# A change to a kernel

A Trainium2 kernel in raw Bass. Each change is traced through the code before it is run; then its result is given, and at the end why.

## The inputs

From the reference program:

~~~python
kernel_name = 'mk_rec_standalone_d1_rec_r8_ea7a4e'
_drawn_inputs = setup_inputs
def setup_inputs(seed: int=0):
    np.random.seed(seed)
    _w = jnp.asarray
    def _rec_inputs():
        import jax
        import jax.numpy as jnp
        _rk = jax.random.key(seed)
        r_input = -0.000520686 + 1.00062 * jax.random.normal(jax.random.fold_in(_rk, 1), (512, 64, 16), jnp.float32)
        return r_input
    r_input = _rec_inputs()
    def _L0_rec_setup():
        import jax, jax.numpy as jnp
        import numpy as np
        BATCH, FIELDS, EMBED = (256, 64, 16)
        LAYERS = [128, 128, 128]
        key = jax.random.key(seed)
        ks = jax.random.split(key, 7)
        inp = {'input': jax.random.normal(ks[0], (BATCH, FIELDS, EMBED), dtype=jnp.float32)}
        in_ch = [FIELDS * FIELDS, FIELDS * LAYERS[0], FIELDS * LAYERS[1]]
        for i, (cin, cout) in enumerate(zip(in_ch, LAYERS)):
            scale = 1.0 / np.sqrt(cin)
            inp[f'W{i}'] = jax.random.uniform(ks[1 + 2 * i], (cout, cin), jnp.float32, -scale, scale)
            inp[f'b{i}'] = jax.random.uniform(ks[2 + 2 * i], (cout,), jnp.float32, -scale, scale)
        return inp
    _L0_rec_all = _L0_rec_setup()
    _L0_rec_in = {k: v for k, v in _L0_rec_all.items() if k in ('W0', 'b0', 'W1', 'b1', 'W2', 'b2')}
    del _L0_rec_all
    return {'r_input': r_input, 'L0_rec_W0': _L0_rec_in['W0'], 'L0_rec_b0': _L0_rec_in['b0'], 'L0_rec_W1': _L0_rec_in['W1'], 'L0_rec_b1': _L0_rec_in['b1'], 'L0_rec_W2': _L0_rec_in['W2'], 'L0_rec_b2': _L0_rec_in['b2']}
def setup_inputs(seed=0):
    import zlib
    import numpy as np
    out = dict(_drawn_inputs(seed))
    spreads = {}
    factors = {}
    for name, (base, spread) in spreads.items():
        noise = np.random.default_rng([zlib.crc32(name.encode()), seed]).standard_normal(out[name].shape)
        drawn = base * np.exp(spread * noise) if base else spread * noise
        out[name] = jnp.asarray(drawn.astype(out[name].dtype))
    for name, factor in factors.items():
        out[name] = (out[name] * factor).astype(out[name].dtype)
    return out
~~~

## The kernel

This version passes the check below.

~~~python
from contextlib import ExitStack
import concourse.bass as bass
from concourse import mybir
F32 = mybir.dt.float32
F32R = mybir.dt.float32r
ALU = mybir.AluOpType
ACT = mybir.ActivationFunctionType
AX = mybir.AxisListType
B, F, D = 512, 64, 16
O = 128
P = 128
L = 3
TILE_B = P // D
HALF = P // 2
HALF_B = TILE_B // 2
TILES = 4
GROUP = TILES * P
GROUP_B = TILES * TILE_B
GROUPS = B // GROUP_B
QUARTERS = 4
QG = GROUPS // QUARTERS
QB = B // QUARTERS
ZT = F // 4 + 1
ZLAST = F // 2
ZCOPIES = 3
UPPER_LOWER, LOWER_UPPER = slice(ZLAST, 2 * ZLAST), slice(2 * ZLAST, 3 * ZLAST)
ZSLOTS = 9
CF = 4
CHUNK = CF * O
CHUNKS = F // CF
YB = 4
HELPED = (1, 4, 7, 10, 13)
HN = len(HELPED)
SUMMED = tuple(c for c in range(CHUNKS) if c not in HELPED)
SN = CF * len(SUMMED)
HSLOTS = 3
POOL_STEPS = HN + 1
LAYER2_AT = 12
OWN_AT = 11
GRAM = HALF_B * F
QUARTER_PARTS = 8
QUARTER_AT = [CHUNKS + 2 + k for k in range(QUARTER_PARTS)]
LOWER_AT = 4
SUM_AT = 6
AHEAD_AT = [9 + t * 46 // (ZT - 1) for t in range(ZT)]
LEFT_PARTS_AT = AHEAD_AT[-1] - 5
LEFT_LOWER_AT = AHEAD_AT[-1] - 4
TURN_AT = 30
SPLIT_AT = AHEAD_AT[-1] + 1
LOWER_AFTER = 3
W2_AT = 10
W1_LEAD = 3
W2_LOADED_AT = 13
POOL_PAIRS = 17
PRODUCTS_AT = ((2, 1, 1, 1, 1), (1, 1, 1, 1, 1), (1, 1, 1, 1, 0), (2, 0, 0, 0, 0))
def zslot(t):
    return t % ZSLOTS
def last_in(t, slots):
    return max(range(t % slots, ZT, slots))
def cin_kernel(nc, x, w0, b0, w1, b1, w2, b2, out):
    with ExitStack() as ctx:
        def sb(name, shape, dt=F32):
            return ctx.enter_context(nc.sbuf_tensor(name, shape, dt))
        def ps(name, shape):
            return ctx.enter_context(nc.psum_tensor(name, shape, F32))
        def sem(name):
            return ctx.enter_context(nc.semaphore(name))
        w1h = sb("w1h", [P, CHUNKS, CHUNK], F32R)
        w1l = sb("w1l", [P, CHUNKS, CHUNK], F32R)
        w2t = sb("w2t", [P, F, O])
        gram = sb("gram", [P, F, QB])
        w0t = sb("w0t", [P, ZT - 1, O])
        w0left = sb("w0left", [P, O], F32R)
        z = sb("z", [P, ZSLOTS, GROUP])
        zleft = sb("zleft", [P, GROUP], F32R)
        xg = sb("xg", [P, GROUP])
        x1h = sb("x1h", [P, GROUP], F32R)
        x1l = sb("x1l", [P, GROUP], F32R)
        x0t = sb("x0t", [P, TILES, F])
        bd = sb("bd", [P, 2, GRAM + HALF_B])
        acc = sb("acc", [P, 2, CF, O])
        prod = sb("prod", [P, HSLOTS, CF, O])
        pacc = sb("pacc", [P, CF, O])
        x2 = sb("x2", [P, 2, O])
        ident = sb("ident", [P, P])
        own = sb("own", [P, TILE_B])
        own_half = sb("own_half", [P, HALF_B])
        b0c = sb("b0c", [P, 1])
        b2c = sb("b2c", [P, 1])
        b0d = sb("b0d", [P, 1])
        b2d = sb("b2d", [P, 1])
        b1r = sb("b1r", [P, O])
        sums = sb("sums", [P, L, B])
        sums0, sums1 = sums[:, 0], sums[:, 1]
        sums2_from_1 = sums[:].rearrange("p l b -> p (l b)")[:, 2 * B - QB:]
        w1raw = w2t[:].rearrange("p f o -> p (f o)")
        w2raw = gram[:].rearrange("p f b -> p (f b)")
        w0raw = w2raw[:, 0:F * F]
        w0pair = w2raw[:, F * F:F * F + ZT * P]
        outs = z[:].rearrange("p t n -> p (t n)")[:, 0:(B // P) * L * O].rearrange(
            "p (r n) -> p r n", r=B // P)
        y = [ps(f"y{i}", [P, CHUNK]) for i in range(YB)]
        l0 = ps("l0", [P, GROUP])
        l2p = ps("l2p", [P, 2, CHUNK])
        xt = ps("xt", [P, TILES, F])
        l2 = xt[:].rearrange("p t f -> p (t f)")[:, 0:QB]
        w0_loaded = sem("w0_loaded")
        w1_loaded = sem("w1_loaded")
        w2_loaded = sem("w2_loaded")
        bias_loaded = sem("bias_loaded")
        ones_set = sem("ones_set")
        consts_made = sem("consts_made")
        pair_made = sem("pair_made")
        far_pair_made = sem("far_pair_made")
        bias_made = sem("bias_made")
        prep_made = sem("prep_made")
        wh_made = sem("wh_made")
        w2_turned = sem("w2_turned")
        w2_kept = sem("w2_kept")
        xg_loaded = sem("xg_loaded")
        b_loaded = [sem(f"b_loaded{i}") for i in range(ZSLOTS)]
        z_made = sem("z_made")
        left_made = sem("left_made")
        left_lowered = sem("left_lowered")
        z_used = sem("z_used")
        xt_made = sem("xt_made")
        x0t_made = sem("x0t_made")
        own_made = sem("own_made")
        bd_made = sem("bd_made")
        x1h_made = sem("x1h_made")
        x1l_made = sem("x1l_made")
        l0_used = sem("l0_used")
        y_made = sem("y_made")
        y_used = [sem(f"y_used{i}") for i in range(YB)]
        acc_step = sem("acc_step")
        prod_made = sem("prod_made")
        pool_step = sem("pool_step")
        x2_made = sem("x2_made")
        l2p_made = sem("l2p_made")
        l2p_used = sem("l2p_used")
        l2_made = sem("l2_made")
        l2_used = sem("l2_used")
        sums_made = sem("sums_made")
        turned = sem("turned")
        outs_made = [sem("outs_made0"), sem("outs_made1")]
        stored = sem("stored")
        W0_STEPS = -(-ZT // 4)
        def steps_before(lead):
            steps = [("w0", r, r % YB) for r in range(W0_STEPS)]
            for i in range(CHUNKS + lead):
                if i < CHUNKS:
                    steps.append(("w1", i, i % YB))
                steps += [("l0", t, None) for t in range(ZT) if t * CHUNKS // ZT == i - lead]
            return steps
        PREP, PE_PREP = steps_before(0), steps_before(W1_LEAD)
        def turned_in(steps):
            return sum(what != "l0" for what, _, _ in steps)
        def parted(what, r):
            return what == "w1" or (what, r) == ("w0", W0_STEPS - 1)
        def parted_in(steps):
            return sum(parted(what, r) for what, r, _ in steps)
        def uses(steps, bank):
            return sum(b == bank for _, _, b in steps)
        def weights(of_w1, what, r, bank, rows):
            if what == "w1":
                return of_w1[:, r, :], y[bank][:]
            return w0left[rows, :], y[bank][rows, 0:O]
        def z_rows(t):
            return P if t < ZT - 1 else ZCOPIES * ZLAST
        def tile_added(tile):
            return SN * tile + 2 * SN
        def x2_ready(tile):
            return tile + 3
        def layer2_ready(tile):
            return tile + 3
        def pool_at(tile, step):
            return POOL_STEPS * tile + (POOL_STEPS + 1 + step)
        FIRST, LAST = slice(0, TILES - 1), slice(TILES - 1, TILES)
        def columns(tiles):
            return slice(tiles.start * P, tiles.stop * P)
        def groups(engine, body):
            body(0, "first")
            with engine.Fori(1, GROUPS - 1) as n:
                body(n, "inner")
            body(GROUPS - 1, "last")
        block = ctx.enter_context(nc.Block())
        @block.sync
        def _(sp):
            def front(n, first):
                if first:
                    rows = x[0:GROUP_B]
                else:
                    rows = x[bass.ds(n * GROUP_B, GROUP_B), :, :]
                    sp.wait_ge(z_made, ZT * n)
                    sp.wait_ge(xt_made, n)
                for half in range(2):
                    sp.dma_start(xg[half * F:(half + 1) * F, :].rearrange("f (b d) -> f b d", d=D),
                                 rows.rearrange("b f d -> f b d")).then_inc(xg_loaded, 16)
                sp.wait_ge(xg_loaded, 32 * n + 32)
                for t in range(ZT):
                    if t >= ZSLOTS:
                        sp.wait_ge(z_used, ZT * n + (t - ZSLOTS + 1))
                    elif not first:
                        sp.wait_ge(z_used, ZT * (n - 1) + (last_in(t, ZSLOTS) + 1))
                    shift, slot = 2 * t, zslot(t)
                    if t < ZT - 1:
                        for half in range(2):
                            sp.dma_start(z[half * F:(half + 1) * F, slot, :],
                                         xg[shift + half:shift + half + F, :]).then_inc(b_loaded[slot], 16)
                    else:
                        rows = z_rows(t)
                        sp.dma_start(z[0:rows, slot, :], xg[shift:shift + rows, :]).then_inc(b_loaded[slot], 32)
            front(0, True)
            with sp.Fori(1, GROUPS) as n:
                front(n, False)
            for r in range(B // P):
                sp.wait_ge(outs_made[r % 2], r // 2 + 1)
                sp.dma_start(out[r * P:(r + 1) * P, :], outs[:, r, :]).then_inc(stored, 16)
            sp.wait_ge(stored, 16 * (B // P))
        def pair_weights(tensor_tensor, shifts):
            for s in shifts:
                to = s * F
                whole = F - s if s < F // 2 else ZLAST
                a = w0raw[:, s:s + (whole - 1) * (F + 1) + 1:F + 1]
                b = w0raw[:, s * F:s * F + (whole - 1) * (F + 1) + 1:F + 1]
                for copy in range(1 if s < F // 2 else ZCOPIES):
                    last = tensor_tensor(w0pair[:, to + copy * ZLAST:to + copy * ZLAST + whole], a, b, ALU.add)
                if s < F // 2:
                    r = F - s
                    a = w0raw[:, r * F:r * F + (s - 1) * (F + 1) + 1:F + 1]
                    b = w0raw[:, r:r + (s - 1) * (F + 1) + 1:F + 1]
                    last = tensor_tensor(w0pair[:, to + r:to + F], a, b, ALU.add)
            return last
        @block.gpsimd
        def _(pool):
            pool.sem_inc(pool_step, POOL_STEPS + 1)
            pool.sem_inc(x2_made, 2)
            nc.gpsimd.memset(ident[:], 0.0)
            nc.gpsimd.memset(own[:], 1.0).then_inc(ones_set, 1)
            pool.wait_ge(ones_set, 1)
            nc.gpsimd.affine_select(out=ident[:], in_=ident[:], compare_op=ALU.not_equal, fill=1.0, base=0,
                                    pattern=[[-1, P]], channel_multiplier=1).then_inc(ones_set, 1)
            nc.gpsimd.affine_select(out=own[:], in_=own[:], compare_op=ALU.is_ge, fill=0.0, base=0,
                                    pattern=[[-D, TILE_B]], channel_multiplier=1).then_inc(ones_set, 1)
            pool.wait_ge(ones_set, 3)
            nc.gpsimd.affine_select(out=own[:], in_=own[:], compare_op=ALU.is_ge, fill=0.0, base=D - 1,
                                    pattern=[[D, TILE_B]], channel_multiplier=-1).then_inc(consts_made, 1)
            def product(n, t):
                slot, rows = zslot(t), z_rows(t)
                of_group = len(range(slot, ZT, ZSLOTS))
                pool.wait_ge(b_loaded[slot], 32 * (of_group * n + t // ZSLOTS + 1))
                nc.gpsimd.tensor_tensor(z[0:rows, slot, :], z[0:rows, slot, :], xg[0:rows, :],
                                        ALU.mult).then_inc(z_made, 1)
            def add_products(tile, h):
                pool.wait_ge(prod_made, HN * tile + (HN + h + 1))
                pool.wait_ge(pool_step, pool_at(tile, h - 1))
                if h == 1:
                    pool.wait_ge(x2_made, x2_ready(tile - 1))
                    nc.gpsimd.tensor_tensor(pacc[:], prod[:, 0], prod[:, 1], ALU.add).then_inc(pool_step, 1)
                else:
                    nc.gpsimd.tensor_tensor(pacc[:], pacc[:], prod[:, h % HSLOTS], ALU.add).then_inc(pool_step, 1)
            def combine(tile, slot):
                pool.wait_ge(acc_step, tile_added(tile))
                pool.wait_ge(pool_step, pool_at(tile, HN - 1))
                nc.gpsimd.tensor_tensor(pacc[:], pacc[:], acc[:, slot], ALU.add).then_inc(pool_step, 1)
                pool.wait_ge(pool_step, pool_at(tile, HN))
                nc.gpsimd.tensor_tensor(pacc[:, 0:2], pacc[:, 0:2], pacc[:, 2:4], ALU.add).then_inc(pool_step, 1)
                pool.wait_ge(pool_step, pool_at(tile, HN + 1))
                pool.wait_ge(l2p_made, layer2_ready(tile - 2))
                nc.gpsimd.tensor_tensor(x2[:, slot], pacc[:, 0], pacc[:, 1], ALU.add).then_inc(x2_made, 1)
            def body(n, kind):
                ahead = iter(range(ZT))
                for j in range(TILES):
                    tile = n * TILES + j
                    def products(step):
                        if kind != "last":
                            for _ in range(PRODUCTS_AT[j][step]):
                                product(n + 1, next(ahead))
                    products(0)
                    if kind != "first" or j > 0:
                        combine(tile - 1, (j - 1) % 2)
                    for h in range(1, HN):
                        products(h)
                        add_products(tile, h)
            pool.wait_ge(w0_loaded, 16)
            pair_weights(nc.gpsimd.tensor_tensor, range(POOL_PAIRS, F // 2 + 1)).then_inc(far_pair_made, 1)
            for t in range(ZT):
                product(0, t)
            groups(pool, body)
            combine(GROUPS * TILES - 1, 1)
        @block.scalar
        def _(act):
            act.sem_inc(l2p_used, 1)
            act.sem_inc(l2_used, 1)
            act.sem_inc(prod_made, HN)
            def load(to, of, loaded):
                part = F * O // 8
                for k in range(8):
                    act.dma_start(to[:, k * part:(k + 1) * part], of[:, k * part:(k + 1) * part]).then_inc(loaded, 16)
            act.dma_start(w0raw, w0).then_inc(w0_loaded, 16)
            act.dma_start(b0c[:], b0.rearrange("(p a) -> p a", a=1)).then_inc(bias_loaded, 16)
            act.dma_start(b2c[:], b2.rearrange("(p a) -> p a", a=1)).then_inc(bias_loaded, 16)
            act.dma_start(b1r[:], b1.rearrange("(a o) -> a o", a=1).to_broadcast((P, O))).then_inc(bias_loaded, 16)
            load(w1raw, w1, w1_loaded)
            def left_parts(n):
                t = ZT - 1
                rows = slice(0, z_rows(t))
                act.wait_ge(z_made, ZT * n + t + 1)
                if not isinstance(n, int) or n > 0:
                    act.wait_ge(z_used, ZT * n)
                nc.scalar.copy(zleft[rows, :], z[rows, zslot(t), :]).then_inc(left_made, 1)
            def fields(n, tiles, first):
                act.wait_ge(xt_made, n + 1)
                if not first:
                    act.wait_ge(acc_step, tile_added((n - 1) * TILES + (tiles.stop - 1)))
                    act.wait_ge(prod_made, HN * TILES * n - HN * TILES + HN * (tiles.stop + 1))
                    act.wait_ge(bd_made, TILES * n - TILES + tiles.stop)
                nc.scalar.copy(x0t[:, tiles, :], xt[:, tiles, :]).then_inc(x0t_made, 1)
            def upper(n, tiles, first):
                if tiles == FIRST:
                    act.wait_ge(z_used, ZT * n + ZT)
                else:
                    act.wait_ge(x1l_made, 2 * n + 1)
                    if not first:
                        act.wait_ge(y_made, CHUNKS * TILES * n)
                nc.scalar.activation(x1h[:, columns(tiles)], l0[:, columns(tiles)], ACT.Identity,
                                     bias=b0c[:, 0:1]).then_inc(x1h_made, 1)
            def layer2_out(tile, to):
                act.wait_ge(l2p_made, layer2_ready(tile))
                nc.scalar.copy(gram[:, :, bass.ds(to, TILE_B)].rearrange("p f (k b) -> p f k b", k=2),
                               l2p[:, :, 0:GRAM].rearrange("p k (b f) -> p f k b", f=F))
                nc.scalar.copy(sums1[:, bass.ds(tile * TILE_B, TILE_B)].rearrange("p (k b) -> p k b", k=2),
                               l2p[:, :, GRAM:GRAM + HALF_B]).then_inc(l2p_used, 1)
            def quarter_out(q):
                act.wait_ge(l2_made, q)
                nc.scalar.activation(sums2_from_1[:, bass.ds(q * QB, QB)], l2, ACT.Identity,
                                     bias=b2d[:, 0:1]).then_inc(l2_used, 1)
            def w2_out(c):
                act.wait_ge(w2_turned, c + 1)
                nc.scalar.copy(w2t[:, CF * c:CF * c + CF, :], l2p[:, c % 2, :].rearrange("p (f o) -> p f o", o=O)) \
                    .then_inc(w2_kept, 1)
            def body(n, kind):
                act.wait_ge(x0t_made, 2 * n + 1)
                for e in range(TILES * CHUNKS):
                    j, c = divmod(e, CHUNKS)
                    tile = n * TILES + j
                    if e == 1 and kind != "first":
                        upper(n, LAST, False)
                    if e == 7 and kind != "first":
                        fields(n, LAST, False)
                    if e == CHUNKS * (TILES - 1):
                        act.wait_ge(x0t_made, 2 * n + 2)
                    if c in HELPED:
                        multiply(tile, j, c)
                    if kind == "first" and W2_AT <= e - 1 < W2_AT + CHUNKS:
                        w2_out(e - 1 - W2_AT)
                    if c == LAYER2_AT + 1 and (kind != "first" or j > 0):
                        before = (n * TILES + (j - 1) + QG * TILES) % (QG * TILES) if kind != "first" else j - 1
                        layer2_out(tile - 1, before * TILE_B)
                    if e == QUARTER_AT[-1] + 1 and kind == "inner":
                        with act.If_eq(act.to_reg(n % QG), 0):
                            quarter_out(n // QG)
                    if e == LEFT_PARTS_AT and kind != "last":
                        left_parts(n + 1)
                    if e == SPLIT_AT and kind != "last":
                        upper(n + 1, FIRST, False)
                        fields(n + 1, FIRST, False)
            def multiply(tile, j, c):
                h = HELPED.index(c)
                act.wait_ge(y_made, CHUNKS * tile + c + 1)
                before = h - HSLOTS if h >= HSLOTS else max(range(h, HN, HSLOTS))
                act.wait_ge(pool_step, pool_at(tile, max(before, 1) - (POOL_STEPS if h < HSLOTS else 0)))
                for k in range(CF):
                    f = CF * c + k
                    last = nc.scalar.activation(prod[:, h % HSLOTS, k, :], y[c % YB][:, k * O:(k + 1) * O],
                                                ACT.Copy, scale=x0t[:, j, f:f + 1])
                last.then_inc(prod_made, 1)
            act.wait_ge(bias_loaded, 48)
            for k, (what, r, bank) in enumerate(PREP):
                if what == "l0":
                    if r == ZT - 1:
                        left_parts(0)
                    continue
                if (what, r) == ("w1", W2_LOADED_AT):
                    load(w2raw, w2, w2_loaded)
                act.wait_ge(prep_made, turned_in(PREP[:k]) + 1)
                if not parted(what, r):
                    nc.scalar.copy(w0t[:, 4 * r:4 * r + 4, :],
                                   y[bank][:].rearrange("p (t o) -> p t o", o=O)).then_inc(y_used[bank], 1)
                    continue
                part, of = weights(w1h, what, r, bank, slice(0, z_rows(ZT - 1)))
                nc.scalar.copy(part, of).then_inc(wh_made, 1)
            for tiles in (FIRST, LAST):
                fields(0, tiles, True)
                upper(0, tiles, True)
            act.wait_ge(bias_made, 1)
            groups(act, body)
            layer2_out(GROUPS * TILES - 1, (QG * TILES - 1) * TILE_B)
            quarter_out(QUARTERS)
            for r in range(0, B // P, 2):
                act.wait_ge(turned, r + 1)
                nc.scalar.copy(outs[:, r, :], y[r][:, 0:L * O]).then_inc(outs_made[0], 1)
        @block.vector
        def _(dve):
            dve.sem_inc(acc_step, SN)
            dve.wait_ge(w0_loaded, 16)
            nc.vector.tensor_copy(w0pair[:, 0:F], w0raw[:, 0:F * F:F + 1])
            for r in range(W0_STEPS):
                shifts = range(max(8 * r, 1), min(8 * r + 8, POOL_PAIRS))
                if shifts:
                    pair_weights(nc.vector.tensor_tensor, shifts).then_inc(pair_made, 1)
            dve.wait_ge(bias_loaded, 48)
            nc.vector.tensor_scalar(b0d[:], b0c[:], float(D), None, ALU.mult)
            nc.vector.tensor_scalar(b2d[:], b2c[:], float(D), None, ALU.mult).then_inc(bias_made, 1)
            def left_lower(n):
                dve.wait_ge(left_made, n + 1)
                part = zleft[LOWER_UPPER, :]
                nc.vector.tensor_tensor(part, z[LOWER_UPPER, zslot(ZT - 1), :], part.bitcast(F32),
                                        ALU.subtract).then_inc(left_lowered, 1)
            def own_rows(tile, j):
                dve.wait_ge(l2p_made, layer2_ready(tile - 2))
                dve.wait_ge(own_made, 1)
                shape = [P, HALF_B, F]
                nc.vector.tensor_tensor(bd[:, j % 2, 0:GRAM].rearrange("p (b f) -> p b f", f=F),
                                        x0t[:, j, :].unsqueeze(1).to_broadcast(shape),
                                        own_half[:].unsqueeze(2).to_broadcast(shape), ALU.mult).then_inc(bd_made, 1)
            def lower(n, tiles):
                dve.wait_ge(x1h_made, 2 * n + (1 if tiles == FIRST else 2))
                cols = columns(tiles)
                nc.vector.scalar_tensor_tensor(out=x1l[:, cols], in0=l0[:, cols], scalar=b0c[:, 0:1],
                                               in1=x1h[:, cols].bitcast(F32), op0=ALU.add,
                                               op1=ALU.subtract).then_inc(x1l_made, 1)
            def sum_elements(n):
                to = sums0[:, bass.ds(n * GROUP_B, GROUP_B)]
                nc.vector.tensor_reduce(to, l0[:].rearrange("p (b d) -> p b d", d=D), AX.X,
                                        ALU.add).then_inc(l0_used, 1)
            def add_fields(tile, j, c):
                m = SUMMED.index(c)
                if m == 0:
                    dve.wait_ge(x2_made, x2_ready(tile - 2))
                dve.wait_ge(y_made, CHUNKS * tile + c + 1)
                for k in range(CF):
                    f = CF * c + k
                    to, of = acc[:, j % 2, k, :], y[c % YB][:, k * O:(k + 1) * O]
                    if m > 0 and k % 2 == 0:
                        dve.wait_ge(acc_step, SN * tile + (SN + CF * (m - 1) + k + 2))
                    if m == 0 and k > 0:
                        ins = nc.vector.tensor_scalar(to, of, x0t[:, j, f:f + 1], None, ALU.mult)
                    else:
                        ins = nc.vector.scalar_tensor_tensor(out=to, in0=of, scalar=x0t[:, j, f:f + 1],
                                                             in1=b1r[:] if m == 0 else to,
                                                             op0=ALU.mult, op1=ALU.add)
                    ins.then_inc(acc_step, 1)
            def body(n, kind):
                dve.wait_ge(x0t_made, 2 * n + 1)
                for e in range(TILES * CHUNKS):
                    j, c = divmod(e, CHUNKS)
                    if e == LOWER_AT and kind != "first":
                        lower(n, LAST)
                    if e == SUM_AT and kind != "first":
                        sum_elements(n)
                    if e == CHUNKS * (TILES - 1):
                        dve.wait_ge(x0t_made, 2 * n + 2)
                    if c in SUMMED:
                        add_fields(n * TILES + j, j, c)
                    if c == OWN_AT:
                        own_rows(n * TILES + j, j)
                    if e == LEFT_LOWER_AT and kind != "last":
                        left_lower(n + 1)
                    if e == SPLIT_AT + LOWER_AFTER and kind != "last":
                        lower(n + 1, FIRST)
            dve.wait_ge(consts_made, 1)
            for slot in range(2):
                nc.vector.tensor_tensor(bd[:, slot, GRAM:GRAM + HALF_B], own[:, 0:HALF_B], own[:, HALF_B:TILE_B], ALU.add)
            nc.vector.tensor_tensor(own_half[:], own[:, 0:HALF_B], own[:, HALF_B:TILE_B], ALU.add).then_inc(own_made, 1)
            for k, (what, r, bank) in enumerate(PREP):
                if what == "l0":
                    if r == ZT - 1:
                        left_lower(0)
                    continue
                if not parted(what, r):
                    continue
                dve.wait_ge(wh_made, parted_in(PREP[:k]) + 1)
                part, of = weights(w1l, what, r, bank, UPPER_LOWER)
                whole, _ = weights(w1h, what, r, bank, UPPER_LOWER)
                nc.vector.tensor_tensor(part, of, whole.bitcast(F32), ALU.subtract).then_inc(y_used[bank], 1)
            lower(0, FIRST)
            lower(0, LAST)
            sum_elements(0)
            groups(dve, body)
            dve.wait_ge(l0_used, GROUPS)
            nc.vector.tensor_scalar(sums0, sums0, b0d[:, 0:1], None, ALU.add).then_inc(sums_made, 1)
            for r in range(1, B // P, 2):
                dve.wait_ge(turned, r + 1)
                nc.vector.tensor_copy(outs[:, r, :], y[r][:, 0:L * O]).then_inc(outs_made[1], 1)
        @block.tensor
        def _(pe):
            pe.sem_inc(l2p_made, 2)
            def by_parts(to, xh, xl, wh, wl, first, last, x_stationary):
                for k, (a, b) in enumerate(((xh, wh), (xh, wl), (xl, wh))):
                    stationary, moving = (a, b) if x_stationary else (b, a)
                    ins = nc.tensor.matmul(to, stationary, moving, start=(first and k == 0), stop=(last and k == 2))
                return ins
            def layer0(n, t):
                rows, slot = z_rows(t), zslot(t)
                if t == ZT - 1:
                    pe.wait_ge(left_lowered, n + 1)
                    nc.tensor.matmul(l0[:], w0left[0:rows, :], zleft[0:rows, :], start=False,
                                     stop=True).then_inc(z_used, 1)
                    return
                pe.wait_ge(z_made, ZT * n + t + 1)
                nc.tensor.matmul(l0[:], w0t[:, t, :], z[:, slot, :], start=(t == 0), stop=False).then_inc(z_used, 1)
            def turn_fields():
                for j in range(TILES):
                    last = nc.tensor.transpose(xt[:, j, :], xg[0:F, j * P:(j + 1) * P], ident[0:F, 0:F])
                last.then_inc(xt_made, 1)
            def turn_w2(c):
                if c >= 2:
                    pe.wait_ge(w2_kept, c - 1)
                for k in range(CF):
                    last = nc.tensor.transpose(l2p[:, c % 2, k * O:(k + 1) * O],
                                               w2raw.rearrange("o (h f) -> o f h", f=F)[:, CF * c + k, :], ident[:])
                last.then_inc(w2_turned, 1)
            def quarter(q, part, fields_kept):
                if part == 0:
                    pe.wait_ge(l2p_used, q * (QG * TILES) + 1)
                    pe.wait_ge(x0t_made, fields_kept)
                each = F // QUARTER_PARTS
                for f in range(part * each, (part + 1) * each):
                    last = nc.tensor.matmul(l2, w2t[:, f, :], gram[:, f, :], start=(f == 0), stop=(f == F - 1))
                if part == QUARTER_PARTS - 1:
                    last.then_inc(l2_made, 1)
            def layer2(tile, slot):
                pe.wait_ge(x2_made, x2_ready(tile))
                pe.wait_ge(bd_made, tile + 1)
                pe.wait_ge(l2p_used, tile + 1)
                for k in range(2):
                    half = slice(k * HALF, (k + 1) * HALF)
                    last = nc.tensor.matmul(l2p[:, k, 0:GRAM + HALF_B], x2[half, slot], bd[half, slot, :],
                                            start=True, stop=True)
                last.then_inc(l2p_made, 1)
            def chunk(tile, j, c):
                before, late = (c - YB) % CHUNKS, c < YB
                if before in HELPED:
                    value = HN * tile + (HN + HELPED.index(before) + 1) - (HN if late else 0)
                    pe.wait_ge(prod_made, value)
                else:
                    value = SN * tile + (SN + CF * SUMMED.index(before) + CF) - (SN if late else 0)
                    pe.wait_ge(acc_step, value)
                cols = slice(j * P, (j + 1) * P)
                by_parts(y[c % YB][:], x1h[:, cols], x1l[:, cols], w1h[:, c, :], w1l[:, c, :],
                         True, True, True).then_inc(y_made, 1)
            pe.wait_ge(consts_made, 1)
            for k, (what, r, bank) in enumerate(PE_PREP):
                if what == "w0":
                    pe.wait_ge(pair_made, min(r, (POOL_PAIRS - 1) // 8) + 1)
                    if 8 * r + 8 > POOL_PAIRS:
                        pe.wait_ge(far_pair_made, 1)
                if what == "l0":
                    if r % 4 == 0:
                        pe.wait_ge(y_used[(r // 4) % YB], uses(PE_PREP[:r // 4 + 1], (r // 4) % YB))
                    layer0(0, r)
                    continue
                if (what, r) == ("w1", 0):
                    pe.wait_ge(w1_loaded, 16 * 8)
                if uses(PE_PREP[:k], bank):
                    pe.wait_ge(y_used[bank], uses(PE_PREP[:k], bank))
                if what == "w0":
                    for t in range(4 * r, min(4 * r + 4, ZT)):
                        rows = z_rows(t)
                        last = nc.tensor.transpose(y[bank][0:rows, (t % 4) * O:(t % 4 + 1) * O],
                                                   w0pair[:, t * P:t * P + rows], ident[:])
                else:
                    raw = w1raw.rearrange("o (h f) -> o f h", f=F)
                    for k4 in range(CF):
                        last = nc.tensor.transpose(y[bank][:, k4 * O:(k4 + 1) * O], raw[:, CF * r + k4, :], ident[:])
                last.then_inc(prep_made, 1)
            turn_fields()
            for i in range(YB):
                pe.wait_ge(y_used[i], uses(PE_PREP, i))
            def body(n, kind):
                for e in range(TILES * CHUNKS):
                    j, c = divmod(e, CHUNKS)
                    tile = n * TILES + j
                    if c == 0 and j in (0, TILES - 1):
                        pe.wait_ge(x1h_made, 2 * n + (2 if j else 1))
                        pe.wait_ge(x1l_made, 2 * n + (2 if j else 1))
                    if e == TURN_AT and kind != "last":
                        pe.wait_ge(x0t_made, 2 * n + 2)
                        pe.wait_ge(l2_used, (n // QG if kind == "inner" else 0) + 1)
                    chunk(tile, j, c)
                    if kind == "first" and W2_AT <= e < W2_AT + CHUNKS:
                        if e == W2_AT:
                            pe.wait_ge(w2_loaded, 16 * 8)
                        turn_w2(e - W2_AT)
                    if c == LAYER2_AT and (kind != "first" or j > 0):
                        if kind == "first" and j == 1:
                            pe.wait_ge(w2_kept, CHUNKS)
                        layer2(tile - 1, (j - 1) % 2)
                    if e in QUARTER_AT and kind == "inner":
                        with pe.If_eq(pe.to_reg(n % QG), 0):
                            quarter(n // QG, QUARTER_AT.index(e), 2 * n + 2)
                    if kind != "last":
                        if e == AHEAD_AT[0]:
                            pe.wait_ge(l0_used, n + 1)
                        if e in AHEAD_AT:
                            layer0(n + 1, AHEAD_AT.index(e))
                        if e == TURN_AT:
                            turn_fields()
            groups(pe, body)
            layer2(GROUPS * TILES - 1, 1)
            for part in range(QUARTER_PARTS):
                quarter(QUARTERS, part, 2 * GROUPS)
            pe.wait_ge(sums_made, 1)
            pe.wait_ge(l2_used, QUARTERS + 1)
            for r in range(B // P):
                for k in range(L):
                    last = nc.tensor.transpose(y[r][:, k * O:(k + 1) * O], sums[:, k, r * P:(r + 1) * P], ident[:])
                last.then_inc(turned, 1)
_INS = ["r_input", "L0_rec_W0", "L0_rec_b0", "L0_rec_W1", "L0_rec_b1", "L0_rec_W2", "L0_rec_b2"]
_OUTS = [((B, L * O), "float32")]
def kernel(**inputs):
    import numpy as _np
    import concourse.bacc as _bacc
    from concourse import mybir as _mybir
    from concourse.bass_utils import run_bass_kernel_spmd as _run
    nc = _bacc.Bacc("TRN2", target_bir_lowering=False, num_devices=1)
    arrays, args = {}, []
    for name in _INS:
        a = _np.ascontiguousarray(inputs[name])
        arrays[f"in_{name}_dram"] = a
        args.append(nc.dram_tensor(f"in_{name}_dram", a.shape, _mybir.dt.from_np(a.dtype), kind="ExternalInput").ap())
    for i, (shape, dtype) in enumerate(_OUTS):
        dt = _mybir.dt.from_np(_np.dtype(dtype))
        args.append(nc.dram_tensor(f"out_{i}_dram", shape, dt, kind="ExternalOutput").ap())
    cin_kernel(nc, *args)
    r = _run(nc, [arrays], core_ids=[0])
    got = tuple(r.results[0][f"out_{i}_dram"] for i in range(len(_OUTS)))
    return got[0]
~~~

## The check

Each version is built for the chip and then run in the instruction-level simulator with its race detector on. The run must end, and the outputs must be finite and agree with the reference within bounds. A version can fail by a data race, a semaphore race, a deadlock, NaN or inf, wrong values, a read of memory that it has not written, or a refusal by the build. The simulator fills memory that was never written with NaN and refuses most reads of bytes that still belong to an earlier tile. The race detector takes semaphore waits and drains, with what follows from them, as order. Queue order serves between TensorE's matmuls and transposes, except in the row-tile case below; on another engine it does not order a compute instruction's write after an earlier compute instruction's read, whatever the distance. It also counts as data races, when nothing orders them, two engines on one PSUM bank and 32-partition quadrant, reads included; two matmuls from different row tiles of one tiling mode into one bank and quadrant; and two Pool instructions in which different Q7 cores both read or both write the same 16 partitions, the cores being counted from each operand's start partition. A wait on an engine's compute instruction covers its earlier compute instructions. Most reads of SBUF or PSUM bytes last written under another tensor's name are refused, padding included.

## Change 1, to the kernel above

~~~diff
--- before.py
+++ after.py
@@ -41,18 +41,18 @@
 QUARTER_PARTS = 8
 QUARTER_AT = [CHUNKS + 2 + k for k in range(QUARTER_PARTS)]
 LOWER_AT = 4
-SUM_AT = 6
-AHEAD_AT = [9 + t * 46 // (ZT - 1) for t in range(ZT)]
-LEFT_PARTS_AT = AHEAD_AT[-1] - 5
-LEFT_LOWER_AT = AHEAD_AT[-1] - 4
+SUM_AT = 0
+AHEAD_AT = [3 + t * 56 // (ZT - 1) for t in range(ZT)]
+LEFT_PARTS_AT = AHEAD_AT[-1] - 4
+LEFT_LOWER_AT = AHEAD_AT[-1] - 3
 TURN_AT = 30
 SPLIT_AT = AHEAD_AT[-1] + 1
-LOWER_AFTER = 3
+LOWER_AFTER = 1
 W2_AT = 10
 W1_LEAD = 3
 W2_LOADED_AT = 13
 POOL_PAIRS = 17
-PRODUCTS_AT = ((2, 1, 1, 1, 1), (1, 1, 1, 1, 1), (1, 1, 1, 1, 0), (2, 0, 0, 0, 0))
+PRODUCTS_AT = ((1, 1, 1, 1, 1), (1, 1, 1, 1, 1), (1, 1, 1, 1, 1), (1, 1, 0, 0, 0))
 def zslot(t):
     return t % ZSLOTS
 def last_in(t, slots):
@@ -76,6 +76,7 @@
         xg = sb("xg", [P, GROUP])
         x1h = sb("x1h", [P, GROUP], F32R)
         x1l = sb("x1l", [P, GROUP], F32R)
+        x1last = sb("x1last", [P, P])
         x0t = sb("x0t", [P, TILES, F])
         bd = sb("bd", [P, 2, GRAM + HALF_B])
         acc = sb("acc", [P, 2, CF, O])
@@ -128,6 +129,7 @@
         own_made = sem("own_made")
         bd_made = sem("bd_made")
         x1h_made = sem("x1h_made")
+        x1last_made = sem("x1last_made")
         x1l_made = sem("x1l_made")
         l0_used = sem("l0_used")
         y_made = sem("y_made")
@@ -316,15 +318,19 @@
                     act.wait_ge(prod_made, HN * TILES * n - HN * TILES + HN * (tiles.stop + 1))
                     act.wait_ge(bd_made, TILES * n - TILES + tiles.stop)
                 nc.scalar.copy(x0t[:, tiles, :], xt[:, tiles, :]).then_inc(x0t_made, 1)
-            def upper(n, tiles, first):
-                if tiles == FIRST:
-                    act.wait_ge(z_used, ZT * n + ZT)
-                else:
-                    act.wait_ge(x1l_made, 2 * n + 1)
-                    if not first:
-                        act.wait_ge(y_made, CHUNKS * TILES * n)
-                nc.scalar.activation(x1h[:, columns(tiles)], l0[:, columns(tiles)], ACT.Identity,
+            def upper_first(n):
+                act.wait_ge(z_used, ZT * n + ZT)
+                nc.scalar.activation(x1h[:, columns(FIRST)], l0[:, columns(FIRST)], ACT.Identity,
                                      bias=b0c[:, 0:1]).then_inc(x1h_made, 1)
+            def keep_last(n):
+                act.wait_ge(x1l_made, 2 * n)
+                nc.scalar.activation(x1last[:], l0[:, columns(LAST)], ACT.Identity,
+                                     bias=b0c[:, 0:1]).then_inc(x1last_made, 1)
+            def upper_last(n, first):
+                act.wait_ge(x1last_made, n + 1)
+                if not first:
+                    act.wait_ge(y_made, CHUNKS * TILES * n)
+                nc.scalar.copy(x1h[:, columns(LAST)], x1last[:]).then_inc(x1h_made, 1)
             def layer2_out(tile, to):
                 act.wait_ge(l2p_made, layer2_ready(tile))
                 nc.scalar.copy(gram[:, :, bass.ds(to, TILE_B)].rearrange("p f (k b) -> p f k b", k=2),
@@ -345,7 +351,7 @@
                     j, c = divmod(e, CHUNKS)
                     tile = n * TILES + j
                     if e == 1 and kind != "first":
-                        upper(n, LAST, False)
+                        upper_last(n, False)
                     if e == 7 and kind != "first":
                         fields(n, LAST, False)
                     if e == CHUNKS * (TILES - 1):
@@ -363,7 +369,8 @@
                     if e == LEFT_PARTS_AT and kind != "last":
                         left_parts(n + 1)
                     if e == SPLIT_AT and kind != "last":
-                        upper(n + 1, FIRST, False)
+                        upper_first(n + 1)
+                        keep_last(n + 1)
                         fields(n + 1, FIRST, False)
             def multiply(tile, j, c):
                 h = HELPED.index(c)
@@ -390,9 +397,11 @@
                     continue
                 part, of = weights(w1h, what, r, bank, slice(0, z_rows(ZT - 1)))
                 nc.scalar.copy(part, of).then_inc(wh_made, 1)
-            for tiles in (FIRST, LAST):
-                fields(0, tiles, True)
-                upper(0, tiles, True)
+            fields(0, FIRST, True)
+            upper_first(0)
+            fields(0, LAST, True)
+            keep_last(0)
+            upper_last(0, True)
             act.wait_ge(bias_made, 1)
             groups(act, body)
             layer2_out(GROUPS * TILES - 1, (QG * TILES - 1) * TILE_B)
@@ -424,13 +433,19 @@
                 nc.vector.tensor_tensor(bd[:, j % 2, 0:GRAM].rearrange("p (b f) -> p b f", f=F),
                                         x0t[:, j, :].unsqueeze(1).to_broadcast(shape),
                                         own_half[:].unsqueeze(2).to_broadcast(shape), ALU.mult).then_inc(bd_made, 1)
-            def lower(n, tiles):
-                dve.wait_ge(x1h_made, 2 * n + (1 if tiles == FIRST else 2))
-                cols = columns(tiles)
+            def lower_first(n):
+                dve.wait_ge(x1h_made, 2 * n + 1)
+                cols = columns(FIRST)
                 nc.vector.scalar_tensor_tensor(out=x1l[:, cols], in0=l0[:, cols], scalar=b0c[:, 0:1],
                                                in1=x1h[:, cols].bitcast(F32), op0=ALU.add,
                                                op1=ALU.subtract).then_inc(x1l_made, 1)
+            def lower_last(n):
+                dve.wait_ge(x1h_made, 2 * n + 2)
+                cols = columns(LAST)
+                nc.vector.tensor_tensor(x1l[:, cols], x1last[:], x1h[:, cols].bitcast(F32),
+                                        ALU.subtract).then_inc(x1l_made, 1)
             def sum_elements(n):
+                dve.wait_ge(x1last_made, n + 1)
                 to = sums0[:, bass.ds(n * GROUP_B, GROUP_B)]
                 nc.vector.tensor_reduce(to, l0[:].rearrange("p (b d) -> p b d", d=D), AX.X,
                                         ALU.add).then_inc(l0_used, 1)
@@ -456,7 +471,7 @@
                 for e in range(TILES * CHUNKS):
                     j, c = divmod(e, CHUNKS)
                     if e == LOWER_AT and kind != "first":
-                        lower(n, LAST)
+                        lower_last(n)
                     if e == SUM_AT and kind != "first":
                         sum_elements(n)
                     if e == CHUNKS * (TILES - 1):
@@ -468,7 +483,7 @@
                     if e == LEFT_LOWER_AT and kind != "last":
                         left_lower(n + 1)
                     if e == SPLIT_AT + LOWER_AFTER and kind != "last":
-                        lower(n + 1, FIRST)
+                        lower_first(n + 1)
             dve.wait_ge(consts_made, 1)
             for slot in range(2):
                 nc.vector.tensor_tensor(bd[:, slot, GRAM:GRAM + HALF_B], own[:, 0:HALF_B], own[:, HALF_B:TILE_B], ALU.add)
@@ -484,8 +499,8 @@
                 part, of = weights(w1l, what, r, bank, UPPER_LOWER)
                 whole, _ = weights(w1h, what, r, bank, UPPER_LOWER)
                 nc.vector.tensor_tensor(part, of, whole.bitcast(F32), ALU.subtract).then_inc(y_used[bank], 1)
-            lower(0, FIRST)
-            lower(0, LAST)
+            lower_first(0)
+            lower_last(0)
             sum_elements(0)
             groups(dve, body)
             dve.wait_ge(l0_used, GROUPS)
~~~

### Trace

1. Hunks in order.
- Constants: `SUM_AT` 6→0; `AHEAD_AT` from 9..55 to 3..59; `LEFT_PARTS_AT` 55, `LEFT_LOWER_AT` 56, `SPLIT_AT` 60, `LOWER_AFTER` 1 (lower at e=61); `PRODUCTS_AT` redistributed.
- New SBUF tensor `x1last` [128,128] fp32; new semaphore `x1last_made`.
- ScalarE: `upper` becomes `upper_first`, `keep_last` (reads PSUM `l0[:, 384:512]`, writes `x1last`), `upper_last` (`x1last` to `x1h`).
- ScalarE body: `upper_last` at e=1; `upper_first(n+1)`, `keep_last(n+1)` at e=60.
- ScalarE prologue: fields, `upper_first(0)`, fields, `keep_last(0)`, `upper_last(0, True)`.
- VectorE: `lower_first` (reads `l0`), `lower_last` (reads `x1last`); `sum_elements` gains a wait on `x1last_made`.
- VectorE body and prologue call the new names.

2. Constants. ZT = 64//4+1 = 17, so `3 + t*56//16` gives 3, 6, 10, 13, 17, 20, 24, 27, 31, 34, 38, 41, 45, 48, 52, 55, 59. There are 17 distinct values, all under 64, so `AHEAD_AT.index(e)` issues each t once. `PRODUCTS_AT` sums to 5+5+5+2 = 17, which matches `range(ZT)`. `x1last` adds 512 bytes per partition, a small growth.

3. Semaphore counts. `x1h_made`: `upper_first(n)` brings it to 2n+1 and `upper_last(n)` to 2n+2, in that order on ScalarE. `x1l_made`: `lower_first(n)` gives 2n+1 and `lower_last(n)` gives 2n+2. `x1last_made` reaches n+1 after `keep_last(n)`. The PE waits `2 * n + (2 if j else 1)` still match these.

4. Who uses `l0`? It is `ps("l0", [P, GROUP])`, 512 fp32 = 2 KiB per partition, one bank over all four quadrants. FIRST is columns 0..383 and LAST is 384..511, both in that bank. The readers are now `upper_first` (ScalarE), `keep_last` (ScalarE), `lower_first` (VectorE) and `sum_elements` (VectorE). The Trainium skill, "PSUM — Partial Sum Buffer", states that two engines on one bank and quadrant collide even when both read and the columns are disjoint. The check counts this as a data race. Each ScalarE/VectorE pair therefore needs a semaphore order.

5. The old chain. `lower(n, FIRST)` waited for `x1h_made` 2n+1. `upper(n, LAST)` waited `act.wait_ge(x1l_made, 2 * n + 1)`, that is, for `lower(n, FIRST)`. `lower(n, LAST)` waited for 2n+2. The reads alternated strictly. The hunk removes that `2 * n + 1` wait, and `keep_last` has `act.wait_ge(x1l_made, 2 * n)` in its place.

6. Does `keep_last(0)` stay apart from `lower_first(0)`?
- `upper_first(0)` raises `x1h_made` to 1.
- VectorE passes `dve.wait_ge(x1h_made, 1)` and reads `l0[:, 0:384]`.
- ScalarE runs `fields(0, LAST, True)`, which waits only on `xt_made` ≥ 1 from TensorE's `turn_fields`, with no link to `lower_first`.
- `keep_last(0)` waits `x1l_made` ≥ 0, which is met at once, and reads `l0[:, 384:512]`.
- In the other direction, `lower_first(0)` does not wait on `x1last_made`. Its one wait covers ScalarE up to `upper_first(0)`, which precedes `keep_last(0)`.

No wait orders the two reads either way. Both fall on one bank and all quadrants, so this is a bank conflict in the prologue.

7. The same pair in the loop. In body 0, `keep_last(1)` waits `x1l_made` ≥ 2, met by `lower_last(0)` in the prologue; `lower_first(1)` makes 3. In body 7, `keep_last(8)` waits for 16 while `lower_first(8)` makes 17. In body 14, `keep_last(15)` waits for 30 against 31. ScalarE issues `keep_last` directly after `upper_first` at e=60, and VectorE issues `lower_first` at e=61 on the `upper_first` increment. The conflict recurs in every group.

8. `sum_elements(n)` against ScalarE. `dve.wait_ge(x1last_made, n + 1)` puts it after `keep_last(n)` and so after `upper_first(n)`. That line closes the pair.

9. TensorE overwriting `l0`. At e=3, `pe.wait_ge(l0_used, n + 1)` waits for `sum_elements(n)`. That wait covers the earlier `lower_first(n)` on VectorE and, through step 8, both ScalarE reads. `upper_last` and `lower_last` no longer touch `l0`, so the earlier `SUM_AT` is safe. `keep_last(n)` follows `act.wait_ge(z_used, ZT * n + ZT)` on the same queue, so the last layer-0 matmul has finished before it reads.

10. `x1last`. It is written by `keep_last(0)` before any read. `upper_last(n)` waits `x1last_made` ≥ n+1, a proper same-engine wait. `lower_last(n)` waits `x1h_made` ≥ 2n+2, which follows it. The overwrite by `keep_last(n+1)` waits `x1l_made` ≥ 2n+2, which is `lower_last(n)`, and that in turn waited for `upper_last(n)`. The value `2 * n` thus guards `x1last` correctly but is one short for the bank.

11. `x1h` and `x1l` overwrites.
- `upper_first(n+1)` waits for `z_used` from the matmul at e=59, which covers the chunks of tiles 0..2 (e ≤ 47).
- Its conflict with the read in `lower_first(n)` is covered through `l0_used` and TensorE.
- `upper_last(n)` keeps `y_made` ≥ 64n.
- `lower_last(n)` inherits that order through `x1h_made`.

All four are ordered.

12. Operands. ScalarE reads PSUM fp32 and writes SBUF. `nc.scalar.copy` from fp32 to float32r writes the rounded upper part. `lower_last` has two SBUF inputs, both starting at partition 0. Nothing breaks a stated operand rule.

13. Deadlock from the new timing?
- Pool `product(n+1, 16)` runs at j=3, step 1, after `combine(tile-1)`. That combine needs VectorE through e=47 and `layer2(tile-3)`, issued at e=28. The product also needs slot 7 reloaded after `z_used` for t=7 (e=27).
- ScalarE `left_parts` at e=55 follows `multiply` at c=7, whose `pool_step` wait is for `add_products` h=4 of tile j=2 (`pool_at(tile, -2)`), earlier on Pool than the product.
- TensorE e=3 needs `product(n+1, 0)`, first in the Pool body. Pool reaches it after the prior body's `add_products` h=4, which needs chunk e=61.
- TensorE t=1 at e=6 needs the product after `combine(tile-1)`, which needs only the previous group.
- t=5 at e=20 is at j=1, step 0, after ScalarE c=13. t=9 at e=34 follows h=3 of j=1 (e=26). t=14 at e=52 follows e=42. t=15 at e=55 is at j=3, step 0.
- VectorE e=0 waits for `keep_last(n)`, which needs only `lower_last(n-1)`.

No cycle appears.

14. Weighing. Counts, shapes, first writes and operands close, and no deadlock was found. The one fault is the unordered pair of steps 6 and 7: ScalarE `keep_last` and VectorE `lower_first` both read the `l0` bank. No wait orders them on any schedule, and the pair is first met in the prologue for group 0. The forecast is a data race reported as a PSUM bank conflict.

Verdict before the run: it fails with a data race (chance of passing: 4 in 100).

### Result

The version failed with a data race.

~~~text
PsumBankConflict: PSUM bank conflict (core 0): DVE READ(l0) and the earlier Activation READ(l0) both use PSUM bank 4, partitions 0-31, and nothing orders them: the earlier instruction is Activation instruction #46 and engine DVE is only synchronized with Activation instructions through #44.
Prior Instruction I-852 : ACT Activation wait:S[x1l_made]>=0 out=[dt.float32@x1last_set:[[128, 128], [1, 128]]] in=[dt.float32@l0_set+384:[[512, 128], [1, 128]], dt.float32@b0c_set:[[1, 128], [1, 1]], 1, 0] func=ActivationFunctionType.Identity  update:S[x1last_made]++1
Current Instruction I-1658 : DVE TensorScalarPtr wait:S[x1h_made]>=1 out=[dt.float32r@x1l_set:[[512, 128], [1, 384]]] in=[dt.float32@l0_set:[[512, 128], [1, 384]], dt.float32@b0c_set:[[1, 128], [1, 1]], dt.float32@x1h_set:[[512, 128], [1, 384]]] op0=AluOpType.add reverse0=False op1=AluOpType.subtract reverse1=False apply_transpose=False is_tensor_scalar_addr=False is_scalar_tensor_tensor=True is_tensor_tensor_scan=False negate_second_output=False  update:S[x1l_made]++1
~~~

## Trying a fix

Steps 6 and 7 found it: ScalarE I-852, `keep_last(0)`, waits only `x1l_made` >= 0, while VectorE I-1658, `lower_first(0)`, waits `x1h_made` >= 1. Both read `l0` in bank 4. `keep_last` must count `lower_first(n)`, hence 2n+1, in every group.

~~~diff
--- before.py
+++ after.py
@@ -324,5 +324,5 @@
                                      bias=b0c[:, 0:1]).then_inc(x1h_made, 1)
             def keep_last(n):
-                act.wait_ge(x1l_made, 2 * n)
+                act.wait_ge(x1l_made, 2 * n + 1)
                 nc.scalar.activation(x1last[:], l0[:, columns(LAST)], ACT.Identity,
                                      bias=b0c[:, 0:1]).then_inc(x1last_made, 1)
~~~

`lower_first(n)` makes `x1l_made` 2n+1, so `keep_last(n)` now follows its `l0` read, and `sum_elements(n)` still follows `x1last_made`. The larger count also covers `lower_last(n-1)` and its read of `x1last`. The new risk is a deadlock at e=60, but `lower_first` needs only `upper_first` and chunks through e=60, whose banks are released by earlier work. `lower_last(n)` cannot raise the count before `keep_last(n)`. A fault elsewhere, hidden by the prologue stop, remains a small risk. Chance of passing: 92 in 100.

The patched version passed the check.

The run confirms that the one-line wait removes the conflict and that no deadlock or second fault follows in the simulator; the patched version was not run on a chip. It cures the fault: `keep_last` no longer overlaps `lower_first`, and the ScalarE work queued behind `keep_last` is held with it. The forecast's "needs only `upper_first` and chunks through e=60" is too narrow: VectorE also passes `left_made`, `x2_made` and `l2p_made` waits before e=61, all met by earlier work.

## Why change 1 failed

The check, and the Trainium skill in "PSUM — Partial Sum Buffer", decide the case: two engines on one bank and quadrant collide, even when both only read and the columns are disjoint.

The version before the change held ScalarE's read of the last columns behind `act.wait_ge(x1l_made, 2 * n + 1)`.

A chip would be harmed where the reads overlap: that page reports `PSUM_COLLISION`, status 1004, and wrong data for colliding readers (not run for this kernel).

The trace in hindsight. Steps 4 to 6 decided it.

Step 13 holds one false item: "`add_products` h=4 of tile j=2 (`pool_at(tile, -2)`)". At c=7, h=2 and `before` = `max(range(2, 5, 3))` = 2, so the wait is `pool_at(tile, 2 - 6)` = `pool_at(tile, -4)`, which is `add_products` h=2 of tile j=2. That is still earlier on Pool than the product, so no cycle follows. The last bullet of that step is too narrow: `keep_last(n)` also follows `upper_first(n)`, which waits for `z_used` of the last layer-0 matmul of group n. That matmul is issued in the previous body, so this adds no cycle either.

The recurrence in step 7 follows from the code, but the failing run stopped in the prologue. The patched version passed with the wait raised in all groups. No step rested on left-out lines.

To carry over. When a change splits or moves the accesses of a PSUM tile, list every read and write of the bank and find, for each pair on two engines that shares a 32-partition quadrant, the waits that order it. A ScalarE read issued after the increment that releases VectorE is not covered by that increment, and disjoint columns do not help.
